# A change to a kernel

A Trainium2 kernel in raw Bass. Each change is traced through the code before it is run; then its result is given, and at the end why.

## The inputs

From the reference program:

~~~python
kernel_name = 'mk_decoder_postln_d1_seqx_r4_8301c0'
~~~

The reference program's inputs, by name, type and shape:

~~~text
x: float32 [2, 1024, 256]
ctx_1024: float32 [2, 77, 256]
mask_SxS2_bf1: bool [1024, 77]
L0_attn_w_qkv: float32 [256, 768]
L0_attn_w_proj: float32 [256, 256]
L0_xattn_Wq: float32 [256, 256]
L0_xattn_bq: float32 [256]
L0_xattn_Wk: float32 [256, 256]
L0_xattn_bk: float32 [256]
L0_xattn_Wv: float32 [256, 256]
L0_xattn_bv: float32 [256]
L0_xattn_Wo: float32 [256, 256]
L0_xattn_bo: float32 [256]
L0_ffn_w1_w: float32 [1024, 256]
L0_ffn_w1_s: float32 [1024]
L0_ffn_w2_w: float32 [1024, 256]
L0_ffn_w2_s: float32 [1024]
L0_ffn_h1_w: float32 [1024, 1024]
L0_ffn_h1_s: float32 [1024]
L0_ffn_h2_w: float32 [1024, 1024]
L0_ffn_h2_s: float32 [1024]
L0_ffn_w3_w: float32 [256, 1024]
L0_ffn_w3_s: float32 [256]
~~~

## The kernel

This version passes the check below. Parts that the changes do not touch are left out, as marked.

~~~python
from contextlib import ExitStack
import numpy as np
import concourse.bass as bass
from concourse import mybir
F32 = mybir.dt.float32
F32R = mybir.dt.float32r
BF16 = mybir.dt.bfloat16
U8 = mybir.dt.uint8
U32 = mybir.dt.uint32
I32 = mybir.dt.int32
ALU = mybir.AluOpType
ACT = mybir.ActivationFunctionType
AXX = mybir.AxisListType.X
P = 128
BATCH, T, D, H, HID, CTX = 2, 1024, 256, 16, 1024, 77
DH = D // H
NT = T // P
KD = D // P
KH = HID // P
NP = H // 2
NG = H // 4
SLOT = 64
MROW = 3 * DH
VW = DH + 1
VROW = H * VW + 16
CP = CTX + 1
CHUNK = 512
NC = T // CHUNK
SCALE = DH ** -0.5
EPS = 1e-5
NEG = -3.0e38
QKBUF = 5
FW = [KD * HID, KD * HID, KH * HID, KH * HID, KH * D]
FO = [sum(FW[:i]) for i in range(6)]
PIECES = 32
PW = FO[5] // PIECES
LOWBITS = 0xFFF
UNITS = [(hh, qt, half) for qt in range(NT) for half in range(1 + qt // 4) for hh in (1, 0)]
NU = len(UNITS)
STEPS = [(g, c, kb) for g in range(NG) for c in range(NC) for kb in range(4 * c + 4)]
LAST = len(STEPS)
NS = LAST // NG
CHUNKS = [(g, c) for g, c, kb in STEPS if kb == 0]
CHUNK_END = [1 + max(s for s in range(LAST) if STEPS[s][:2] == gc) for gc in CHUNKS]
def on_diagonal(s):
    return STEPS[s][2] >= 4 * STEPS[s][1]
def pair_base(p):
    return NS * (p // 2) - (6 if p % 2 == 0 else 0)
def stage_step(p):
    return pair_base(p) - 13
def turn_step(p, i):
    return pair_base(p) - 12 + i
def max_step(p, u):
    return pair_base(p) - 8 + u // 4
def rows_step(p):
    return pair_base(p) - 2
def y_step(n):
    return CHUNK_END[n] + (1 if n % 2 == 0 else 2)
FIRST_STEP = stage_step(0)
FINAL_STEP = y_step(2 * NG - 1)
SHARED = 6
def check_steps(n):
    first = max_step(NP - 1, NU - 1) + 1
    return first + n * (LAST - first) // PIECES
def norm_step(t):
    return (y_step(2 * NG - 2) if t < NT // 2 else FINAL_STEP - NT // 2) + 1 + t
ROUNDS = []
for _s in range(FIRST_STEP, FINAL_STEP + 1):
    ROUNDS += [("turn", p, i) for p in range(NP) for i in range(4) if turn_step(p, i) == _s]
    ROUNDS += [("rows", p, 0) for p in range(NP) if rows_step(p) == _s]
    ROUNDS += [("y", n, 0) for n in range(2 * NG) if y_step(n) == _s]
    if _s == 0:
        EARLY = len(ROUNDS)
ROUND_AT = {r: n for n, r in enumerate(ROUNDS)}
XSTAGE, XTURN, XMAX, XROWS = 8, 7, 6, 5
XLAST = NC * NG
XROUNDS = []
for _s in range(-XSTAGE, XLAST + 2):
    XROUNDS += [("turn", _s + XTURN, i) for i in range(2) if 0 <= _s + XTURN < NP]
    XROUNDS += [("rows", _s + XROWS, 0)] if 0 <= _s + XROWS < NP else []
    XROUNDS += [("y", _s - 2, 0)] if 0 <= _s - 2 < XLAST else []
    if _s == 0:
        XEARLY = len(XROUNDS)
XROUND_AT = {r: n for n, r in enumerate(XROUNDS)}
XUNITS = [(0, 3), (3, 3), (6, 2)]
XSHARED = 3 * XMAX
XNORM = NG + 2
FFN_STEP = XNORM + NT // 2 + 3
FFN_BANKS = 6
def norm_bank(k, what, t):
    if k == 0:
        if t < NT // 2:
            return {"yt": 0, "proj": 1, "xt": 0, "q": 1}[what]
        return {"yt": 0, "proj": 2, "xt": 4, "q": 6}[what] + t % 2
    return {"yt": 0, "proj": 1, "xt": 0}[what] + (6 if t >= NT // 2 else 0)
def norm_stages(k, s):
    first = [XNORM + t if k else norm_step(t) for t in range(NT)]
    lags = {"yt": 0, "proj": 1, "xt": 3} | ({} if k else {"q": 4})
    return [(what, t) for what, lag in lags.items() for t in range(NT) if first[t] + lag == s]
def bank_before(k, what, t):
    uses = [u for s in range(norm_step(NT - 1) + 5) for u in norm_stages(k, s)]
    uses = [u for u in uses[:uses.index((what, t))] if norm_bank(k, *u) == norm_bank(k, what, t)]
    return uses[-1] if uses else None
def decoder_layer(nc, a):
    with ExitStack() as ctx:
        def sb(name, shape, dt):
            return ctx.enter_context(nc.sbuf_tensor(name, shape, dt))
        ffn_w = sb("ffn_w", [P, FO[5]], F32)
        w_qkv = sb("w_qkv", [P, KD, 3 * D], F32)
        w_proj = sb("w_proj", [P, KD, D], F32)
        w_q = sb("w_q", [P, KD, D], F32)
        w_o = sb("w_o", [P, KD, D], F32)
        bias_q = sb("bias_q", [P, D], F32)
        bias_k = sb("bias_k", [P, D], F32)
        bias_v = sb("bias_v", [P, D], F32)
        bias_o = sb("bias_o", [P, D], F32)
        scale_w3 = sb("scale_w3", [P, D], F32)
        scales = sb("scales", [P, 4, KH], F32)
        cos_t = sb("cos_t", [P, NT, DH], F32)
        sin_t = sb("sin_t", [P, NT, DH], F32)
        ident = sb("ident", [P, P], F32)
        ident_bf = sb("ident_bf", [P, P], BF16)
        causal_bf = sb("causal_bf", [P, P], BF16)
        ones = sb("ones", [P, 1], F32)
        minus_half = sb("minus_half", [P, 1], F32)
        xmask_bias = sb("xmask_bias", [P, NT, CP], BF16)
        xmask_t = sb("xmask_t", [P, T], BF16)
        kx_t = sb("kx_t", [P, NP, 2 * CP], F32R)
        vx = sb("vx", [P, VROW], F32)
        tok = sb("tok", [P, NT, D], F32)
        low_bits = sb("low_bits", [P, PW], U32)
        low_max = sb("low_max", [P, 1], F32)
        low_any = sb("low_any", [1, 1], I32)
        max_raw = sb("max_raw", [P, 2, 2, 2, NT], F32)
        max_split = sb("max_split", [P, 2, 2, 2, NT], F32R)
        max_rows = sb("max_rows", [32, 2, P], F32R)
        recip = sb("recip", [P, 16], F32)
        stats = sb("stats", [P, 2, 6], F32)
        mean_var = sb("mean_var", [P, 2, 2], F32)
        var_eps = sb("var_eps", [P, 2, 1], F32)
        rstd = sb("rstd", [P, 2, 1], F32)
        arena = (nc.sbuf_base + 31) // 32 * 32
        def at(name, shape, dt, offset):
            return nc.alloc_sbuf_tensor_at(name, shape, dt, offset=arena + offset)
        O_V, O_QK, O_STAGE, O_T = 0, 9216, 25600, 33792
        O_P = O_T + QKBUF * 8192
        O_Y = O_P + 16384
        v_sb = at("v_sb", [P, NT, VROW], F32, O_V)
        qk_tok = at("qk_tok", [P, 2, NP, NT, 2 * DH], F32, O_QK)
        x_tok = at("x_tok", [P, NT, D], F32, O_T + 3 * 8192)
        stage = [at(f"stage_{n}", [P, NT * 2, 4, DH], F32R, O_STAGE + 4096 * i)
                 for i, n in enumerate("qk")]
        turned = [[at(f"{n}_t{b}", [P, T], F32R, O_T + 8192 * b + 4096 * i) for i, n in enumerate("qk")]
                  for b in range(QKBUF)]
        x_t = at("x_t", [P, KD, T], F32, O_T + 8192 * (QKBUF - 1))
        prob = [at(f"prob{i}", [P, CHUNK], F32, O_P + 2048 * i) for i in range(8)]
        y_sb = at("y_sb", [P, CHUNK], F32, O_Y)
        rope_a = [at(f"rope_a{i}", [P, CHUNK], F32, O_P + 2048 * i) for i in range(2)]
        rope_b = [at(f"rope_b{i}", [P, CHUNK], F32, O_P + 4096 + 2048 * i) for i in range(2)]
        w_kv = at("w_kv", [P, 2, KD, D], F32, O_P + 8192)
        ctx_t = at("ctx_t", [P, KD, CTX], F32, O_P + 12288)
        kx_tok = at("kx_tok", [P, NP, 2, DH], F32, O_P + 13312)
        y_t = [at(f"y_t{i}", [P, KD, P], F32, O_T + 4 * 8192 + 1024 * i) for i in range(2)]
        x1_t = [at(f"x1_t{i}", [P, KD, P], F32, O_T + 4 * 8192 + 2048 + 1024 * i) for i in range(2)]
        resid = [at(f"resid{i}", [P, D], F32, O_T + 4 * 8192 + 4096 + 1024 * i) for i in range(2)]
        qx_t = [at(f"qx_t{i}", [P, T], F32R, O_T + 4096 * i if i < 6 else O_QK + 8192 + 4096 * (i - 6)) for i in range(NP)]
        xmask_u8 = at("xmask_u8", [P, NT, CTX], U8, O_T)
        xmask_t_u8 = at("xmask_t_u8", [CTX, T], U8, O_T + 4096)
        x_hl = [at(f"x_{n}", [P, KD, T], F32R, 8192 * i) for i, n in enumerate(("hi", "lo"))]
        hid = [[at(f"hid{b}_{n}", [P, KH, CHUNK], F32R, 25600 + 32768 * b + 16384 * i)
                for i, n in enumerate(("hi", "lo"))] for b in range(2)]
        act_raw = [at(f"act_raw{i}", [P, CHUNK], F32, 16384 + 2048 * i) for i in range(3)]
        silu_sb = at("silu_sb", [P, CHUNK], F32, 22528)
        resid_f = [at(f"resid_f{i}", [P, D], F32, O_Y + 1024 * i) for i in range(2)]
        bank = [ctx.enter_context(nc.psum_tensor(f"bank{i}", [P, CHUNK], F32)) for i in range(8)]
        def sem(name):
            return ctx.enter_context(nc.semaphore(name))
        w_in, mask_in, ffn_scratch_in, ffn_in = sem("w_in"), sem("mask_in"), sem("ffn_scratch_in"), sem("ffn_in")
        qkv_in = sem("qkv_in")
        set_pool, set_dve = sem("set_pool"), sem("set_dve")
        names = """next_in x_in filled qk_mm v_mm rope_mul rope_add v_evac
            ctx_mm ctx_add ctx_stage ctx_lo ctx_turn ctx_evac
            stage_hi stage_lo round_mm turn_evac rows_evac rows_in0 rows_in1 y_norm
            max_mm max_red max_op score_mm exp_done select_done av_done y_evac
            check_op flag_mm flag_set
            yt_mm yt_evac proj_mm ln_add ln_stats ln_aggr ln_eps ln_rstd ln_done xt_mm xt_evac
            q_mm q_add bo_add x_lo
            xstage_hi xstage_lo xround_mm xturn_evac xrows_evac xrows_in0 xrows_in1 xy_norm
            xmax_mm xmax_red xmax_op xscore_mm xexp_done xmask_dve xmask_pool xav_done xy_evac
            ffn_mm ffn_act ffn_gate act_hi act_lo ffn_out out_done""".split()
        S = {n: sem(n) for n in names}
        first, last = S[names[0]].num, S[names[-1]].num
        assert last - first == len(names) - 1
        def load_sequence(sp, b, arrived):
            sp.dma_start(x_t[:], a["x_t"][bass.ds(b, 1)].rearrange("o (k p) t -> p (o k) t", p=P)).then_inc(arrived, 16)
            sp.dma_start(ctx_t[:], a["ctx_t"][bass.ds(b, 1)].rearrange("o (k p) t -> p (o k) t", p=P)).then_inc(arrived, 16)
            for i, n in enumerate(("w_k", "w_v")):
                sp.dma_start(w_kv[:, i], a[n].rearrange("(k p) n -> p k n", p=P)).then_inc(arrived, 16)
        with nc.Block() as block:
            @block.sync
            def _(sp):
                sp.dma_start(xmask_u8[:], a["mask"].rearrange("(t p) k -> p t k", p=P)).then_inc(mask_in, 16)
                sp.dma_start(xmask_t_u8[:], a["mask_t"]).then_inc(mask_in, 16)
                load_sequence(sp, 0, qkv_in)
                sp.dma_start(w_qkv[:], a["w_qkv"].rearrange("(k p) n -> p k n", p=P)).then_inc(qkv_in, 16)
                sp.dma_start(cos_t[:], a["cos"]).then_inc(qkv_in, 16)
                sp.dma_start(sin_t[:], a["sin"]).then_inc(qkv_in, 16)
            @block.gpsimd
            def _(pool):
                pool.memset(ident[:], 0.0).then_inc(set_pool, 1)
                pool.memset(ident_bf[:], 0.0).then_inc(set_pool, 1)
                pool.memset(causal_bf[:], 0.0).then_inc(set_pool, 1)
                pool.memset(ones[:], 1.0).then_inc(set_pool, 1)
                pool.memset(minus_half[:], -0.5).then_inc(set_pool, 1)
                pool.memset(kx_t[:].bitcast(F32), 0.0).then_inc(set_pool, 1)
                pool.memset(vx[:], 1.0).then_inc(set_pool, 1)
                pool.wait_ge(set_pool, 7)
                for m in (ident, ident_bf):
                    pool.affine_select(out=m[:], in_=m[:], compare_op=ALU.not_equal, fill=1.0, base=0,
                                       pattern=[[-1, P]], channel_multiplier=1).then_inc(set_pool, 1)
                pool.affine_select(out=causal_bf[:], in_=causal_bf[:], compare_op=ALU.is_ge, fill=NEG, base=0,
                                   pattern=[[-1, P]], channel_multiplier=1).then_inc(set_pool, 1)
            @block.vector
            def _(dve):
                dve.memset(xmask_bias[:], 0.0).then_inc(set_dve, 1)
                dve.wait_ge(mask_in, 32)
                dve.wait_ge(set_dve, 1)
                dve.tensor_scalar(xmask_bias[:, :, 0:CTX], xmask_u8[:], 1.0, -NEG, ALU.subtract,
                                  ALU.mult).then_inc(set_dve, 1)
                dve.tensor_copy(xmask_t[0:CTX], xmask_t_u8[:]).then_inc(set_dve, 1)
        with nc.Fori(0, BATCH) as b:
            with nc.Block() as block:
                build_sequence(nc, block, b, dict(locals()), S)
            nc.all_engine_barrier(sems_to_clear=range(first, last + 1))
def build_sequence(nc, block, b, L, S):
    a = L["a"]
    bank, ident, tok, turned, stage, prob = (L[k] for k in ("bank", "ident", "tok", "turned", "stage", "prob"))
    x_t, qk_tok, x_tok, v_sb, y_sb, kx_t, vx = (L[k] for k in ("x_t", "qk_tok", "x_tok", "v_sb", "y_sb", "kx_t", "vx"))
    w_kv, ctx_t, kx_tok = L["w_kv"], L["ctx_t"], L["kx_tok"]
    max_raw, max_split, max_rows, recip = L["max_raw"], L["max_split"], L["max_rows"], L["recip"]
    y_t, x1_t, resid, resid_f, qx_t = L["y_t"], L["x1_t"], L["resid"], L["resid_f"], L["qx_t"]
# ... lines 242 to 245 left out
    A_BANK, S_BANK, Y_BANK, R_BANK = bank[0:2], bank[2:6], bank[6], bank[7]
    def round_bank(n, early):
        return Y_BANK if n < early and n % 2 else R_BANK
    def qkt(p, which):
        return turned[p % QKBUF][which]
    def unit_bank(n):
        return bank[n % SHARED] if n < 2 * NU else A_BANK[n % 2]
    def x_unit_bank(n):
        return bank[n % SHARED] if n < XSHARED else A_BANK[n % 2]
    def v_window(v, h):
        return v[:, VW * h:VW * h + 32]
    def consumer(rounds, n, prefix):
        kind = rounds[n][0]
        count = sum(r[0] == kind for r in rounds[:n + 1])
        name = {"turn": "turn_evac", "rows": "rows_evac", "y": "y_norm"}[kind]
        return S[prefix + name], count * (2 if kind == "y" else 1)
    def w_view(i, dtype):
        n = D if i == 4 else HID
        v = ffn_w[:, FO[i]:FO[i + 1]]
        return (v if dtype is F32 else v.bitcast(dtype)).rearrange("p (k n) -> p k n", n=n)
    @block.sync
    def _(sp):
        with sp.If(b == 0):
# ... lines 269 to 275 left out
            sp.wait_ge(ffn_scratch_in, 16 * 5)
            for i, name in enumerate(("w1", "w2", "h1", "h2", "w3")):
                sp.dma_start(w_view(i, F32), a["scratch_" + name].rearrange("(k p) n -> p k n", p=P)).then_inc(ffn_in, 16)
        for p in range(NP):
            if p == 6:
                sp.wait_ge(S["score_mm"], 4 * NS * 2)
                sp.dma_start(x_tok[:], a["x"][bass.ds(b, 1)].rearrange("o (t p) n -> p (o t) n", p=P)).then_inc(S["x_in"], 16)
            sp.wait_ge(S["rows_evac"], p + 1)
            sp.wait_ge(S["turn_evac"], 4 * p + 4)
            sp.wait_ge(S["max_mm"], NU * (p + 1))
            for hh in range(2):
                for r in range(2):
# ... lines 288 to 309 left out
    def _(pe):
        mm = pe.matmul
        def project_qkv(t):
            if t >= 2:
                pe.wait_ge(S["rope_mul"], 3 * (t - 1))
                pe.wait_ge(S["v_evac"], t - 1)
            qk, v = bank[2 + t % 2], bank[4 + t % 2]
            xs = x_t[:, :, P * t:P * (t + 1)]
            for k in range(KD):
                i = mm(qk[:], xs[:, k], L["w_qkv"][:, k, 0:2 * D], start=k == 0, stop=k == KD - 1)
            i.then_inc(S["qk_mm"], 1)
            for k in range(KD):
                i = mm(v[:, 0:D], xs[:, k], L["w_qkv"][:, k, 2 * D:3 * D], start=k == 0, stop=k == KD - 1)
            i.then_inc(S["v_mm"], 1)
        def project_ctx():
            for i in range(2):
                for k in range(KD):
                    m = mm(bank[i][0:CTX, 0:D], ctx_t[:, k], w_kv[:, i, k], start=k == 0, stop=k == KD - 1)
                m.then_inc(S["ctx_mm"], 1)
        def turn_ctx(j):
            if j == 0:
                pe.wait_ge(S["ctx_stage"], 3)
            for q in range(4):
                m = pe.transpose(bank[j][:, P * q:P * q + CTX], ctx_pair(4 * j + q), ident[0:CTX, 0:CTX])
            m.then_inc(S["ctx_turn"], 1)
        def ctx_pair(p):
            return stage[1][0:CTX, 2 * p:2 * p + 2].rearrange("p h a e -> p (h a e)").bitcast(F32)
        def use_round(rounds, at, key, prefix):
            n, early = at[key], XEARLY if prefix else EARLY
            if n >= 1 and n >= early:
                pe.wait_ge(*consumer(rounds, n - 1, prefix))
            if 2 <= n <= early:
                pe.wait_ge(*consumer(rounds, n - 2, prefix))
            return round_bank(n, early)
        def values_bank_free(rounds, early, prefix):
            pe.wait_ge(*consumer(rounds, early - 1, prefix))
            pe.wait_ge(*consumer(rounds, early - 2, prefix))
        def turn(p, i):
            if i == 0:
                pe.wait_ge(S["stage_hi"], 2 * (p + 1))
                pe.wait_ge(S["stage_lo"], 2 * (p + 1))
            out = use_round(ROUNDS, ROUND_AT, ("turn", p, i), "")
            st = stage[i // 2][:].bitcast(F32)
            for q in range(4):
                t = 4 * (i % 2) + q
                m = pe.transpose(out[:, P * q:P * (q + 1)], st[:, 2 * t:2 * t + 2].rearrange("p h a e -> p (h a e)"), ident[:])
            m.then_inc(S["round_mm"], 1)
        def max_unit(p, u):
            n = NU * p + u
            if u == 0:
                pe.wait_ge(S["turn_evac"], 4 * (p + 1))
            ahead = SHARED if p < 2 else 2
            if n >= ahead:
                pe.wait_ge(S["max_red"], n - ahead + 1)
            hh, qt, half = UNITS[u]
            k0, k1 = CHUNK * half, min(CHUNK * (half + 1), P * (qt + 1))
            out, r = unit_bank(n), slice(SLOT * hh, SLOT * (hh + 1))
            diagonal = k1 == P * (qt + 1)
            m = mm(out[:, 0:k1 - k0], qkt(p, 0)[r, P * qt:P * (qt + 1)], qkt(p, 1)[r, k0:k1], start=True, stop=not diagonal)
            if diagonal:
                m = mm(out[:, k1 - k0 - P:k1 - k0], L["ident_bf"][:], L["causal_bf"][:], start=False, stop=True)
            m.then_inc(S["max_mm"], 1)
        def rows(p):
            pe.wait_ge(S["max_op"], 3 * (p + 1))
            out = use_round(ROUNDS, ROUND_AT, ("rows", p, 0), "")
            src = max_split[:, p % 2].rearrange("p h r t -> p (h r t)").bitcast(F32)
            pe.transpose(out[0:32, 0:P], src, ident[:]).then_inc(S["round_mm"], 1)
        def y_turn(n):
            pe.wait_ge(S["y_evac"], n + 1)
            use_round(ROUNDS, ROUND_AT, ("y", n, 0), "")
            for i in range(4):
                m = pe.transpose(R_BANK[:, P * i:P * (i + 1)], y_sb[:, P * i:P * (i + 1)], ident[:])
            m.then_inc(S["round_mm"], 1)
        def score(s, j):
            g, c, kb = STEPS[s]
            if s % NS == 0 and j == 0:
                pe.wait_ge(S["rows_in0"], 64 * (g + 1))
                pe.wait_ge(S["rows_in1"], 64 * (g + 1))
            q0 = max(0, kb - 4 * c) * P
            if s:
                pe.wait_ge(S["exp_done"], 4 * (s - 1) + j + 1)
            elif j == 0:
                pe.wait_ge(S["max_red"], 2 * NU)
            p, r = 2 * g + j // 2, slice(SLOT * (j % 2), SLOT * (j % 2 + 1))
            mm(S_BANK[j][:, 0:CHUNK - q0], qkt(p, 1)[r, P * kb:P * (kb + 1)],
               qkt(p, 0)[r, CHUNK * c + q0:CHUNK * (c + 1)], start=True, stop=True).then_inc(S["score_mm"], 1)
        def values(s):
            g, c, kb = STEPS[s]
            pe.wait_ge(S["exp_done"], 4 * s + 4)
            diag = max(0, kb - 4 * c) if kb >= 4 * c else 0
            if on_diagonal(s):
                pe.wait_ge(S["select_done"], 4 * sum(on_diagonal(i) for i in range(s + 1)))
            n = CHUNKS.index((g, c))
            if s == 0:
# ... lines 404 to 407 left out
            for j in range(4):
                m = mm(Y_BANK[32 * j:32 * (j + 1), q0:CHUNK], v_window(v_sb[:, kb], 4 * g + j),
                       prob[4 * (s % 2) + j][:, 0:CHUNK - q0], start=kb == 0, stop=kb == 4 * c + 3)
            m.then_inc(S["av_done"], 1)
        def norm_out(k, what, t):
            before = bank_before(k, what, t)
            if before:
                n = NT * k + before[1] + 1
                pe.wait_ge(S[{"yt": "yt_evac", "proj": "ln_add", "xt": "xt_evac", "q": "q_add"}[before[0]]], n)
                if k and before[0] == "xt":
                    pe.wait_ge(S["x_lo"], before[1] + 1)
            return bank[norm_bank(k, what, t)]
        def y_to_features(k, t):
            if t == 0:
                pe.wait_ge(S["xy_norm" if k else "y_norm"], 8 if k else 14)
                pe.wait_ge(S["xmax_red" if k else "max_red"], (3 if k else NU) * NP)
            if t == NT // 2:
                pe.wait_ge(S["xy_norm" if k else "y_norm"], 16)
                pe.wait_ge(S["xy_evac" if k else "exp_done"], XLAST if k else 4 * LAST)
            out = norm_out(k, "yt", t)
            for i in range(KD):
                m = pe.transpose(out[:, P * i:P * (i + 1)], tok[:, t, P * i:P * (i + 1)], ident[:])
            m.then_inc(S["yt_mm"], 1)
        def project_out(k, t):
            pe.wait_ge(S["yt_evac"], NT * k + t + 1)
            out = norm_out(k, "proj", t)
            for i in range(KD):
                m = mm(out[:, 0:D], y_t[t % 2][:, i], L["w_o" if k else "w_proj"][:, i], start=i == 0, stop=i == KD - 1)
            m.then_inc(S["proj_mm"], 1)
        def x_to_features(k, t):
            pe.wait_ge(S["ln_done"], NT * k + t + 1)
            out = norm_out(k, "xt", t)
            for i in range(KD):
                m = pe.transpose(out[:, P * i:P * (i + 1)], tok[:, t, P * i:P * (i + 1)], ident[:])
            m.then_inc(S["xt_mm"], 1)
        def project_q(t):
            pe.wait_ge(S["xt_evac"], t + 1)
            out = norm_out(0, "q", t)
            if t == NT // 2:
                pe.wait_ge(S["y_evac"], 2 * NG)
            for i in range(KD):
                m = mm(out[:, 0:D], x1_t[t % 2][:, i], L["w_q"][:, i], start=i == 0, stop=i == KD - 1)
            m.then_inc(S["q_mm"], 1)
        def norm_products(k, s, which):
            for what, t in norm_stages(k, s):
                if what == "yt" and what in which:
                    y_to_features(k, t)
                if what == "proj" and what in which:
                    project_out(k, t)
                if what == "xt" and what in which:
                    x_to_features(k, t)
                if what == "q" and what in which:
                    project_q(t)
        def x_turn(p, i):
            if i == 0:
                pe.wait_ge(S["xstage_lo"], p + 1)
                pe.wait_ge(S["xstage_hi"], p + 1)
            out = use_round(XROUNDS, XROUND_AT, ("turn", p, i), "x")
            st = stage[0][:].bitcast(F32)
            for q in range(4):
                t = 4 * i + q
                m = pe.transpose(out[:, P * q:P * (q + 1)], st[:, 2 * t:2 * t + 2].rearrange("p h a e -> p (h a e)"), ident[:])
            m.then_inc(S["xround_mm"], 1)
        def x_max(p, u):
            n = 3 * p + u
            if u == 0:
                pe.wait_ge(S["xturn_evac"], 2 * (p + 1))
            ahead = SHARED if n < XSHARED else 2
            if n >= ahead:
                pe.wait_ge(S["xmax_red"], n - ahead + 1)
            t0, nt = XUNITS[u]
            out = x_unit_bank(n)[:, 0:2 * CP * nt]
            mask = L["xmask_bias"][:, t0:t0 + nt].unsqueeze(2).to_broadcast([P, nt, 2, CP])
            mm(out.rearrange("p (t h k) -> p t h k", h=2, k=CP), L["ident_bf"][:], mask, start=True, stop=False)
            for i in range(nt):
                t = t0 + i
                m = mm(out[:, 2 * CP * i:2 * CP * (i + 1)], qx_t[p][:, P * t:P * (t + 1)], kx_t[:, p], start=False, stop=i == nt - 1)
            m.then_inc(S["xmax_mm"], 1)
        def x_rows(p):
            pe.wait_ge(S["xmax_op"], 2 * (p + 1))
            out = use_round(XROUNDS, XROUND_AT, ("rows", p, 0), "x")
            src = max_split[:, p % 2].rearrange("p h r t -> p (h r t)").bitcast(F32)
            pe.transpose(out[0:32, 0:P], src, ident[:]).then_inc(S["xround_mm"], 1)
        def x_scores(s):
            c, g = divmod(s, NG)
            if c == 0:
                pe.wait_ge(S["xrows_in0"], 64 * (g + 1))
                pe.wait_ge(S["xrows_in1"], 64 * (g + 1))
            if s == 0:
                pe.wait_ge(S["xmax_red"], XSHARED)
            for j in range(4):
                if s:
                    pe.wait_ge(S["xexp_done"], 4 * (s - 1) + j + 1)
                p, hh = 2 * g + j // 2, j % 2
                r = slice(SLOT * hh, SLOT * (hh + 1))
                mm(S_BANK[j][0:CTX, :], kx_t[r, p, CP * hh:CP * hh + CTX],
                   qx_t[p][r, CHUNK * c:CHUNK * (c + 1)], start=True, stop=True).then_inc(S["xscore_mm"], 1)
        def x_values(s):
            g = s % NG
            if s == 0:
                values_bank_free(XROUNDS, XEARLY, "x")
            pe.wait_ge(S["xmask_dve"], 2 * s + 2)
            pe.wait_ge(S["xmask_pool"], 2 * s + 2)
            if s:
                pe.wait_ge(S["xy_evac"], s)
            for j in range(4):
                m = mm(Y_BANK[32 * j:32 * (j + 1), :], v_window(vx[0:CTX], 4 * g + j),
                       prob[4 * (s % 2) + j][0:CTX, :], start=True, stop=True)
            m.then_inc(S["xav_done"], 1)
        def x_y_turn(n):
            pe.wait_ge(S["xy_evac"], n + 1)
            use_round(XROUNDS, XROUND_AT, ("y", n, 0), "x")
            for i in range(4):
                m = pe.transpose(R_BANK[:, P * i:P * (i + 1)], y_sb[:, P * i:P * (i + 1)], ident[:])
            m.then_inc(S["xround_mm"], 1)
        def group_free(c, n):
            q = 36 * c + n - FFN_BANKS
            if q < 0:
                return
            c, n = q // 36, q % 36
            if n < 16 and n % 2 == 0:
                pe.wait_ge(S["ffn_act"], 24 * c + n // 2 + 1)
            elif n < 16:
                pe.wait_ge(S["ffn_gate"], 8 * c + n // 2 + 1)
            elif n < 32:
                pe.wait_ge(S["ffn_act"], 24 * c + n - 16 + 8 + 1)
            else:
                pe.wait_ge(S["ffn_out"], 4 * c + n - 32 + 1)
        def ffn(exact):
            dt = F32R if exact else F32
            def view(ap):
                return ap if exact else ap.bitcast(F32)
            for c in range(NC):
                tokens = slice(CHUNK * c, CHUNK * (c + 1))
                pe.wait_ge(S["xt_evac"], NT + 4 * (c + 1))
                pe.wait_ge(S["x_lo"], 4 * (c + 1))
                for m in range(KH):
                    for i in range(2):
                        n = 2 * m + i
                        group_free(c, n)
                        out = bank[(36 * c + n) % FFN_BANKS]
                        for k in range(KD):
                            for part in range(2):
                                o = mm(out[:], w_view(i, dt)[:, k, P * m:P * (m + 1)], view(x_hl[part][:, k, tokens]),
                                       start=k + part == 0, stop=(k, part) == (KD - 1, 1))
                        o.then_inc(S["ffn_mm"], 1)
                    if c == 0:
                        norm_products(1, FFN_STEP + m, ("yt", "proj", "xt"))
                for layer in range(2):
                    src = hid[layer]
                    for m in range(KH):
                        n = 16 + 8 * layer + m
                        group_free(c, n)
                        out = bank[(36 * c + n) % FFN_BANKS]
                        for k in range(KH):
                            if m == 0:
                                pe.wait_ge(S["act_hi"], 24 * c + 8 * layer + k + 1)
                                pe.wait_ge(S["act_lo"], 24 * c + 8 * layer + k + 1)
                            for part in range(2):
                                o = mm(out[:], w_view(2 + layer, dt)[:, k, P * m:P * (m + 1)], view(src[part][:, k]),
                                       start=k + part == 0, stop=(k, part) == (KH - 1, 1))
                        o.then_inc(S["ffn_mm"], 1)
                for i in range(4):
                    n = 32 + i
                    group_free(c, n)
                    out = bank[(36 * c + n) % FFN_BANKS]
                    for k in range(KH):
                        if i == 0:
                            pe.wait_ge(S["act_hi"], 24 * c + 16 + k + 1)
                            pe.wait_ge(S["act_lo"], 24 * c + 16 + k + 1)
                        for part in range(2):
                            o = mm(out[:, 0:D], view(hid[0][part][:, k, P * i:P * (i + 1)]), w_view(4, dt)[:, k],
                                   start=k + part == 0, stop=(k, part) == (KH - 1, 1))
                    o.then_inc(S["ffn_mm"], 1)
        pe.wait_ge(set_pool, 10)
        pe.wait_ge(set_dve, 3)
        pe.wait_ge(qkv_in, 16 * 7)
        for t in range(NT):
            project_qkv(t)
            if t == 1:
                project_ctx()
            if t == 5:
                turn_ctx(0)
            if t == 6:
                turn_ctx(1)
        pe.wait_ge(S["v_evac"], NT)
        pe.wait_ge(S["rope_mul"], 3 * NT)
        pe.wait_ge(S["ctx_evac"], 4)
        pe.wait_ge(w_in, 16 * 9)
        for s in range(FIRST_STEP, norm_step(NT - 1) + 5):
            units = [(p, u) for p in range(NP) for u in range(NU) if max_step(p, u) == s]
            for j in range(4):
                if 0 <= s < LAST:
                    score(s, j)
                for unit in units[j:j + 1]:
                    max_unit(*unit)
                for kind, i, k in ROUNDS:
                    if kind == "turn" and j == 1 and turn_step(i, k) == s:
                        turn(i, k)
                    if kind == "rows" and j == 1 and rows_step(i) == s:
                        rows(i)
                    if kind == "y" and j == 3 and y_step(i) == s:
                        y_turn(i)
            norm_products(0, s, ("yt", "proj"))
            if 0 <= s - 1 < LAST:
                values(s - 1)
            norm_products(0, s, ("xt", "q"))
        with pe.If(b == 0):
            pe.wait_ge(S["check_op"], PIECES + 3)
            pe.wait_ge(S["q_add"], NT)
            mm(Y_BANK[0:1, 0:1], low_max[:], L["ones"][:], start=True, stop=True).then_inc(S["flag_mm"], 1)
            pe.wait_ge(S["flag_set"], 1)
        pe.wait_ge(S["q_add"], NT)
        for s in range(-XSTAGE, FFN_STEP):
            if 0 <= s + XTURN < NP:
                x_turn(s + XTURN, 0)
            if 0 <= s < XLAST:
                x_scores(s)
            if 0 <= s + XTURN < NP:
                x_turn(s + XTURN, 1)
            if 0 <= s + XMAX < NP:
                for u in range(3):
                    x_max(s + XMAX, u)
            if 0 <= s + XROWS < NP:
                x_rows(s + XROWS)
            if 0 <= s - 1 < XLAST:
                x_values(s - 1)
            if 0 <= s - 2 < XLAST:
                x_y_turn(s - 2)
            norm_products(1, s, ("yt", "proj", "xt"))
        pe.wait_ge(ffn_in, 16 * 5)
        with pe.register("low_bits_any") as found:
            pe.reg_load(found, low_any[0:1, 0:1])
            with pe.If_eq(found, 0):
                ffn(exact=True)
            with pe.If_ne(found, 0):
                ffn(exact=False)
    @block.scalar
    def _(act):
        def evac_round(rounds, at, key, prefix, out, name, rows=P, columns=CHUNK):
            act.wait_ge(S[prefix + "round_mm"], at[key] + 1)
            src = round_bank(at[key], XEARLY if prefix else EARLY)[0:rows, 0:columns]
            act.activation(out, src, ACT.Copy).then_inc(S[prefix + name], 1)
        def v_evac(t):
            act.wait_ge(S["v_mm"], t + 1)
            if t == 0:
                act.wait_ge(S["filled"], 3)
            act.activation(v_sb[:, t, 0:H * VW].rearrange("p (h w) -> p h w", w=VW)[:, :, 0:DH],
                           bank[4 + t % 2][:, 0:D].rearrange("p (h e) -> p h e", e=DH), ACT.Copy).then_inc(S["v_evac"], 1)
        def ctx_evac(j):
            act.wait_ge(S["ctx_turn"], j + 1)
            for hh in range(2):
                r = slice(SLOT * hh, SLOT * (hh + 1))
                act.activation(kx_t[r, 4 * j:4 * j + 4, CP * hh:CP * hh + CTX],
                               bank[j][r].rearrange("p (q k) -> p q k", k=P)[:, :, 0:CTX], ACT.Copy).then_inc(S["ctx_evac"], 1)
        def turn_evac(p, i):
            if p >= QKBUF:
                act.wait_ge(S["score_mm"], 4 * NS * ((p - QKBUF) // 2 + 1))
            c = CHUNK * (i % 2)
            evac_round(ROUNDS, ROUND_AT, ("turn", p, i), "", qkt(p, i // 2)[:, c:c + CHUNK], "turn_evac")
        def rows_evac(p):
            if p >= 2:
                act.wait_ge(S[f"rows_in{p % 2}"], 64 * (p // 2))
            evac_round(ROUNDS, ROUND_AT, ("rows", p, 0), "", max_rows[:, p % 2], "rows_evac", 32, P)
        def exps(s, heads):
            g, c, kb = STEPS[s]
            n = CHUNK - max(0, kb - 4 * c) * P
            if s >= 2 and heads[0] == 0:
                act.wait_ge(S["av_done"], s - 1)
            for j in heads:
                act.wait_ge(S["score_mm"], 4 * s + j + 1)
                act.activation(prob[4 * (s % 2) + j][:, 0:n], S_BANK[j][:, 0:n], ACT.Exp, scale=SCALE).then_inc(S["exp_done"], 1)
        def yt_evac(k, t):
            n = NT * k + t
            act.wait_ge(S["yt_mm"], n + 1)
            if n >= 2:
                act.wait_ge(S["proj_mm"], n - 1)
            else:
                act.wait_ge(S["score_mm"], 4 * NS * (NG - 1))
            act.activation(y_t[t % 2][:], bank[norm_bank(k, "yt", t)][:, 0:D].rearrange("p (k n) -> p k n", k=KD), ACT.Copy).then_inc(S["yt_evac"], 1)
        def xt_evac(k, t):
            act.wait_ge(S["xt_mm"], NT * k + t + 1)
            if k == 0 and t >= 2:
                act.wait_ge(S["q_mm"], t - 1)
            out = x_hl[0][:, :, P * t:P * (t + 1)] if k else x1_t[t % 2][:]
            act.activation(out, bank[norm_bank(k, "xt", t)][:, 0:D].rearrange("p (k n) -> p k n", k=KD), ACT.Copy).then_inc(S["xt_evac"], 1)
        def norm_evacs(k, s):
            for what, t in norm_stages(k, s):
                if what == "yt":
                    yt_evac(k, t)
                if what == "xt":
                    xt_evac(k, t)
        def x_exps(s):
            if s >= 2:
                act.wait_ge(S["xav_done"], s - 1)
            for j in range(4):
                act.wait_ge(S["xscore_mm"], 4 * s + j + 1)
                act.activation(prob[4 * (s % 2) + j][0:CTX], S_BANK[j][0:CTX, :], ACT.Exp, scale=SCALE).then_inc(S["xexp_done"], 1)
        act.wait_ge(set_pool, 10)
        for t in range(NT):
            v_evac(t)
            if t == 5:
                ctx_evac(0)
            if t == 6:
                ctx_evac(1)
        act.wait_ge(S["rope_add"], NT)
        for s in range(FIRST_STEP, norm_step(NT - 1) + 5):
            if 0 <= s < LAST:
                exps(s, (0, 1))
            for kind, i, j in ROUNDS:
                if kind == "turn" and turn_step(i, j) == s:
                    turn_evac(i, j)
                if kind == "rows" and rows_step(i) == s:
                    rows_evac(i)
            if 0 <= s < LAST:
                exps(s, (2, 3))
            norm_evacs(0, s)
        act.wait_ge(S["q_mm"], NT)
        act.wait_ge(S["ln_done"], NT)
        for s in range(-XSTAGE, FFN_STEP):
            if 0 <= s + XTURN < NP:
                evac_round(XROUNDS, XROUND_AT, ("turn", s + XTURN, 0), "x", qx_t[s + XTURN][:, 0:CHUNK], "turn_evac")
            if 0 <= s < XLAST:
                x_exps(s)
            if 0 <= s + XTURN < NP:
                evac_round(XROUNDS, XROUND_AT, ("turn", s + XTURN, 1), "x", qx_t[s + XTURN][:, CHUNK:T], "turn_evac")
            if 0 <= s + XROWS < NP:
                p = s + XROWS
                if p >= 2:
                    act.wait_ge(S[f"xrows_in{p % 2}"], 64 * (p // 2))
                else:
                    act.wait_ge(S[f"rows_in{p % 2}"], 64 * NG)
                evac_round(XROUNDS, XROUND_AT, ("rows", p, 0), "x", max_rows[:, p % 2], "rows_evac", 32, P)
            if s == XNORM:
                act.wait_ge(S["xstage_lo"], NP)
                act.wait_ge(S["xstage_hi"], NP)
            norm_evacs(1, s)
        for c in range(NC):
            for m in range(KH):
                act.wait_ge(S["ffn_mm"], 36 * c + 2 * m + 1)
                if c or m:
                    act.wait_ge(S["ffn_gate"], 8 * c + m)
                act.activation(silu_sb[:], bank[(36 * c + 2 * m) % FFN_BANKS][:], ACT.Silu, scale=scales[:, 0, m:m + 1]).then_inc(S["ffn_act"], 1)
                if c == 0:
                    norm_evacs(1, FFN_STEP + m)
            for layer in range(2):
                for m in range(KH):
                    r = 24 * c + 8 + 8 * layer + m
                    n = 36 * c + 16 + 8 * layer + m
                    act.wait_ge(S["ffn_mm"], n + 1)
                    act.wait_ge(S["act_hi"], r - 2)
                    act.wait_ge(S["act_lo"], r - 2)
                    act.activation(act_raw[r % 3][:], bank[n % FFN_BANKS][:], ACT.Gelu, scale=scales[:, 2 + layer, m:m + 1]).then_inc(S["ffn_act"], 1)
    @block.vector
    def _(dve):
        tt = dve.tensor_tensor
        def rope(t):
            dve.wait_ge(S["qk_mm"], t + 1)
            if t >= 2:
                dve.wait_ge(S["rope_add"], t - 1)
            x = bank[2 + t % 2][:].rearrange("p (h e) -> p h e", e=DH)
            ra, rb = (r[t % 2][:].rearrange("p (h e) -> p h e", e=DH) for r in (L["rope_a"], L["rope_b"]))
            cos, sin = (L[n][:, t].unsqueeze(1).to_broadcast([P, 2 * H, DH]) for n in ("cos_t", "sin_t"))
            h = DH // 2
            tt(ra, x, cos, ALU.mult).then_inc(S["rope_mul"], 1)
            tt(rb[:, :, 0:h], x[:, :, h:DH], sin[:, :, 0:h], ALU.mult).then_inc(S["rope_mul"], 1)
            tt(rb[:, :, h:DH], x[:, :, 0:h], sin[:, :, h:DH], ALU.mult).then_inc(S["rope_mul"], 1)
        def ctx_add():
            dve.wait_ge(S["ctx_mm"], 1)
            tt(kx_tok[0:CTX].rearrange("p a h e -> p (a h e)"), bank[0][0:CTX, 0:D], L["bias_k"][0:CTX], ALU.add).then_inc(S["ctx_add"], 1)
            dve.wait_ge(S["ctx_mm"], 2)
            tt(vx[0:CTX, 0:H * VW].rearrange("p (h w) -> p h w", w=VW)[:, :, 0:DH],
               bank[1][0:CTX, 0:D].rearrange("p (h e) -> p h e", e=DH),
               L["bias_v"][0:CTX].rearrange("p (h e) -> p h e", e=DH), ALU.add).then_inc(S["ctx_add"], 1)
            dve.wait_ge(S["ctx_add"], 1)
            dve.wait_ge(S["filled"], 3)
            k = kx_tok[0:CTX].rearrange("p a h e -> p (a h) e")
            st = stage[1][0:CTX]
            for i, part in enumerate((0, 2)):
                dve.tensor_copy(st[:, :, part], k).then_inc(S["ctx_stage"], 1)
            dve.wait_ge(S["ctx_stage"], 2)
# ... lines 789 to 804 left out
        def reduce_unit(p, u):
            n = NU * p + u
            hh, qt, half = UNITS[u]
            if u == 0 and p >= 2:
                dve.wait_ge(S["max_op"], 3 * (p - 1))
            dve.wait_ge(S["max_mm"], n + 1)
            k = min(CHUNK, P * (qt + 1) - CHUNK * half)
            dve.tensor_reduce(max_raw[:, p % 2, hh, half, qt:qt + 1], unit_bank(n)[:, 0:k], AXX, ALU.max).then_inc(S["max_red"], 1)
        def split_max(p):
            raw, sp = max_raw[:, p % 2], max_split[:, p % 2]
            dve.wait_ge(S["max_red"], NU * (p + 1))
            tt(raw[:, :, 0, 4:NT], raw[:, :, 0, 4:NT], raw[:, :, 1, 4:NT], ALU.max).then_inc(S["max_op"], 1)
            dve.wait_ge(S["max_op"], 3 * p + 1)
            if p >= 2:
                dve.wait_ge(S["round_mm"], ROUND_AT[("rows", p - 2, 0)] + 1)
            dve.tensor_scalar(sp[:, :, 0], raw[:, :, 0], -1.0, None, ALU.mult).then_inc(S["max_op"], 1)
            dve.wait_ge(S["max_op"], 3 * p + 2)
            dve.scalar_tensor_tensor(out=sp[:, :, 1], in0=raw[:, :, 0], scalar=-1.0, in1=sp[:, :, 0].bitcast(F32),
                                     op0=ALU.mult, op1=ALU.subtract).then_inc(S["max_op"], 1)
        def y_evac(n, x=""):
            if n:
                at, rounds = (XROUND_AT, "xround_mm") if x else (ROUND_AT, "round_mm")
                dve.wait_ge(S[rounds], at[("y", n - 1, 0)] + 1)
            dve.wait_ge(S[x + "av_done"], n + 1 if x else CHUNK_END[n])
            dve.tensor_copy(y_sb[:], Y_BANK[:]).then_inc(S[x + "y_evac"], 1)
        def y_norm(n, x=""):
            at = XROUND_AT if x else ROUND_AT
            dve.wait_ge(S[x + "round_mm"], at[("y", n, 0)] + 1)
            g, c = (n % NG, n // NG) if x else CHUNKS[n]
            y = R_BANK[:].rearrange("p (i j e) -> p i j e", i=4, j=4)
            rc = recip[:].rearrange("p (i j o) -> p i j o", i=4, j=4)
            if n:
                dve.wait_ge(S[x + "y_norm"], 2 * n)
            dve.reciprocal(rc, y[:, :, :, DH:DH + 1]).then_inc(S[x + "y_norm"], 1)
            dve.wait_ge(S[x + "y_norm"], 2 * n + 1)
            out = tok[:, 4 * c:4 * c + 4, 4 * DH * g:4 * DH * (g + 1)].rearrange("p i (j e) -> p i j e", e=DH)
            tt(out, y[:, :, :, 0:DH], rc.to_broadcast([P, 4, 4, DH]), ALU.mult).then_inc(S[x + "y_norm"], 1)
        def check_piece(n):
            with dve.If(b == 0):
              if n == 0:
                dve.wait_ge(ffn_in, 16 * 5)
              dve.wait_ge(S["check_op"], n + 1)
              tt(low_bits[:], low_bits[:], ffn_w[:, PW * n:PW * (n + 1)].bitcast(U32), ALU.bitwise_or).then_inc(S["check_op"], 1)
        def ln_stats(n, xr):
            dve.wait_ge(S["ln_add"], n + 1)
            dve.bn_stats(stats[:, n % 2], xr).then_inc(S["ln_stats"], 1)
            dve.wait_ge(S["ln_stats"], n + 1)
            dve.bn_aggr(mean_var[:, n % 2], stats[:, n % 2]).then_inc(S["ln_aggr"], 1)
        def ln_finish(n, xr):
            dve.wait_ge(S["ln_rstd"], n + 1)
            dve.wait_ge(S["ln_aggr"], n + 1)
            dve.tensor_scalar(tok[:, n % NT], xr, mean_var[:, n % 2, 0:1], rstd[:, n % 2], ALU.subtract, ALU.mult).then_inc(S["ln_done"], 1)
        def residual(k, t):
            n = NT * k + t
            dve.wait_ge(S["proj_mm"], n + 1)
            if n >= 2:
                dve.wait_ge(S["ln_done"], n - 1)
            dve.wait_ge(S["bo_add"] if k else S["x_in"], t + 1 if k else 16)
            tt(resid[t % 2][:], bank[norm_bank(k, "proj", t)][:, 0:D], x_tok[:, t], ALU.add).then_inc(S["ln_add"], 1)
            ln_stats(n, resid[t % 2][:])
        def q_add(t):
            dve.wait_ge(S["q_mm"], t + 1)
            tt(qk_tok[:, 0, :, t], bank[norm_bank(0, "q", t)][:, 0:D].rearrange("p (a e) -> p a e", a=NP),
               L["bias_q"][:].rearrange("p (a e) -> p a e", a=NP), ALU.add).then_inc(S["q_add"], 1)
        def x_stage_hi(p):
            if p:
                dve.wait_ge(S["xround_mm"], XROUND_AT[("turn", p - 1, 1)] + 1)
            else:
                dve.wait_ge(S["q_add"], NT)
            src = qk_tok[:, 0, p].rearrange("p t (h e) -> p (t h) e", h=2).unsqueeze(2).to_broadcast([P, 2 * NT, 2, DH])
            dve.tensor_copy(stage[0][:, :, 0:2], src).then_inc(S["xstage_hi"], 1)
        def x_reduce(p, u):
            n = 3 * p + u
            if u == 0:
                if p >= 2:
                    dve.wait_ge(S["xmax_op"], 2 * (p - 1))
            dve.wait_ge(S["xmax_mm"], n + 1)
            t0, nt = XUNITS[u]
            src = x_unit_bank(n)[:, 0:2 * CP * nt].rearrange("p (t h k) -> p t h k", h=2, k=CP)[:, :, :, 0:CTX]
            dst = max_raw[:, p % 2, :, 0, t0:t0 + nt].rearrange("p h t -> p t h")
            dve.tensor_reduce(dst, src, AXX, ALU.max).then_inc(S["xmax_red"], 1)
        def x_split_max(p):
            raw, sp = max_raw[:, p % 2], max_split[:, p % 2]
            dve.wait_ge(S["xmax_red"], 3 * (p + 1))
            if p >= 2:
                dve.wait_ge(S["xround_mm"], XROUND_AT[("rows", p - 2, 0)] + 1)
            dve.tensor_scalar(sp[:, :, 0], raw[:, :, 0], -1.0, None, ALU.mult).then_inc(S["xmax_op"], 1)
            dve.wait_ge(S["xmax_op"], 2 * p + 1)
            dve.scalar_tensor_tensor(out=sp[:, :, 1], in0=raw[:, :, 0], scalar=-1.0, in1=sp[:, :, 0].bitcast(F32),
                                     op0=ALU.mult, op1=ALU.subtract).then_inc(S["xmax_op"], 1)
        def x_mask(s):
            for j in range(2):
                dve.wait_ge(S["xexp_done"], 4 * s + j + 1)
                pr = prob[4 * (s % 2) + j][0:CTX]
                tt(pr, pr, L["xmask_t"][0:CTX, CHUNK * (s // NG):CHUNK * (s // NG + 1)], ALU.mult).then_inc(S["xmask_dve"], 1)
        def input_lo(t):
            dve.wait_ge(S["xt_evac"], NT + t + 1)
            sl = slice(P * t, P * (t + 1))
            tt(x_hl[1][:, :, sl], bank[norm_bank(1, "xt", t)][:, 0:D].rearrange("p (k n) -> p k n", k=KD),
               x_hl[0][:, :, sl].bitcast(F32), ALU.subtract).then_inc(S["x_lo"], 1)
        def norm_work(k, s):
            for what, t in norm_stages(k, s):
                if what == "proj":
                    residual(k, t)
            for what, t in norm_stages(k, s - 1):
                if what == "proj":
                    ln_finish(NT * k + t, resid[t % 2][:])
            for what, t in norm_stages(k, s):
                if what == "q":
                    q_add(t)
                if what == "xt" and k:
                    input_lo(t)
        def hi_part(r, dst):
            dve.tensor_copy(dst, act_raw[r % 3][:]).then_inc(S["act_hi"], 1)
# ... lines 919 to 925 left out
        for s in range(FIRST_STEP, norm_step(NT - 1) + 5):
# ... lines 927 to 929 left out
            for p in range(NP):
                for u in range(NU):
                    if max_step(p, u) == s:
                        reduce_unit(p, u)
                if max_step(p, NU - 1) == s:
                    split_max(p)
            for n in range(PIECES):
                if check_steps(n) == s:
                    check_piece(n)
            for n in range(2 * NG):
                if y_step(n) == s:
                    y_norm(n)
# ... lines 942 to 944 left out
        with dve.If(b == 0):
            dve.wait_ge(S["check_op"], PIECES + 1)
            dve.tensor_scalar(low_bits[:], low_bits[:], LOWBITS, None, ALU.bitwise_and).then_inc(S["check_op"], 1)
            dve.wait_ge(S["check_op"], PIECES + 2)
            dve.tensor_reduce(low_max[:], low_bits[:], AXX, ALU.max).then_inc(S["check_op"], 1)
            dve.wait_ge(S["flag_mm"], 1)
            dve.tensor_copy(low_any[:], Y_BANK[0:1, 0:1]).then_inc(S["flag_set"], 1)
# ... lines 952 to 1000 left out
    def _(pool):
# ... lines 1002 to 1006 left out
        def rope_add(t):
            pool.wait_ge(S["rope_mul"], 3 * (t + 1))
            out = qk_tok[:, :, :, t].rearrange("p a b e -> p (a b) e")
            ra, rb = (r[t % 2][:].rearrange("p (a e) -> p a e", a=2 * NP) for r in (L["rope_a"], L["rope_b"]))
            pt(out, ra, rb, ALU.add).then_inc(S["rope_add"], 1)
        def stage_lo(p):
            for i in range(2):
                pool.wait_ge(S["stage_hi"], 2 * p + i + 1)
                src = qk_tok[:, i, p].rearrange("p t (h e) -> p (t h) e", h=2)
                pt(stage[i][:, :, 1 if i else 2], src, stage[i][:, :, 0].bitcast(F32), ALU.subtract).then_inc(S["stage_lo"], 1)
        def select(s):
            if not on_diagonal(s):
                return
            for j in range(4):
                pool.wait_ge(S["exp_done"], 4 * s + j + 1)
                pr = prob[4 * (s % 2) + j][:, 0:P]
                pool.affine_select(out=pr, in_=pr, compare_op=ALU.is_ge, fill=0.0, base=0,
                                   pattern=[[1, P]], channel_multiplier=-1).then_inc(S["select_done"], 1)
        def ln_rstd(n):
            pool.wait_ge(S["ln_aggr"], n + 1)
            if n >= 2:
                pool.wait_ge(S["ln_done"], n - 1)
            pool.tensor_scalar(var_eps[:, n % 2], mean_var[:, n % 2, 1:2], EPS, None, ALU.add).then_inc(S["ln_eps"], 1)
            pool.wait_ge(S["ln_eps"], n + 1)
            pt(rstd[:, n % 2], var_eps[:, n % 2], L["minus_half"][:], ALU.pow).then_inc(S["ln_rstd"], 1)
# ... lines 1032 to 1047 left out
        for s in range(-XSTAGE, FFN_STEP):
# ... lines 1049 to 1053 left out
            if 0 <= s < XLAST:
                for j in range(2, 4):
                    pool.wait_ge(S["xexp_done"], 4 * s + j + 1)
                    pr = prob[4 * (s % 2) + j][0:CTX]
                    pt(pr, pr, L["xmask_t"][0:CTX, CHUNK * (s // NG):CHUNK * (s // NG + 1)], ALU.mult).then_inc(S["xmask_pool"], 1)
            if 0 <= s - XNORM - 1 < NT:
                ln_rstd(NT + s - XNORM - 1)
# ... lines 1061 to 1070 left out
def rope_tables():
    half = DH // 2
    theta = (np.float32(1.0) / np.float32(10000.0) ** (np.arange(half, dtype=np.float32) / np.float32(half))).astype(np.float32)
    freqs = (np.arange(T, dtype=np.float32)[:, None] * theta[None, :]).astype(np.float32)
    cos = np.repeat(np.cos(freqs), 2, axis=-1).astype(np.float32)
    sin = np.repeat(np.sin(freqs), 2, axis=-1).astype(np.float32)
    sin[:, :half] *= -1
    return [np.ascontiguousarray(t.reshape(NT, P, DH).transpose(1, 0, 2)) for t in (cos, sin)]
def kernel(**inputs):
# ... lines 1080 to 1097 left out
    for name, arr in arrays.items():
        arr = np.ascontiguousarray(arr)
        feeds["in_" + name] = arr
        aps[name] = nc.dram_tensor("in_" + name, arr.shape, mybir.dt.from_np(arr.dtype), kind="ExternalInput").ap()
    for name in ("w1", "w2", "h1", "h2", "w3"):
        aps["scratch_" + name] = nc.dram_tensor("scratch_" + name, arrays[name].shape, F32).ap()
    aps["out"] = nc.dram_tensor("out_0", (BATCH, T, D), F32, kind="ExternalOutput").ap()
# ... lines 1105 to 1108 left out
~~~

## The check

Each version is built for the chip and then run in the instruction-level simulator with its race detector on. The run must end, and the outputs must be finite and agree with the reference within bounds. A version can fail by a data race, a semaphore race, a deadlock, NaN or inf, wrong values, a read of memory that it has not written, or a refusal by the build. The simulator fills memory that was never written with NaN and refuses most reads of bytes that still belong to an earlier tile.

## Change 1, to the kernel above

~~~diff
--- before.py
+++ after.py
@@ -44,16 +44,20 @@
 CHUNK_END = [1 + max(s for s in range(LAST) if STEPS[s][:2] == gc) for gc in CHUNKS]
 def on_diagonal(s):
     return STEPS[s][2] >= 4 * STEPS[s][1]
-def pair_base(p):
-    return NS * (p // 2) - (6 if p % 2 == 0 else 0)
+LEAD = 14
+def spread(group):
+    steps = range(NS * group - LEAD, NS * (group + 1) - LEAD)
+    widths = [CHUNK // P - max(0, STEPS[s % NS][2] - 4 * STEPS[s % NS][1]) for s in steps]
+    return [next(s for i, s in enumerate(steps) if sum(widths[:i + 1]) * 2 * NU > k * sum(widths)) for k in range(2 * NU)]
+SPREAD = [spread(g) for g in range(NG)]
+def max_step(p, u):
+    return SPREAD[p // 2][NU * (p % 2) + u]
+def turn_step(p, i):
+    return max_step(p, 0) - 4 + i
 def stage_step(p):
-    return pair_base(p) - 13
-def turn_step(p, i):
-    return pair_base(p) - 12 + i
-def max_step(p, u):
-    return pair_base(p) - 8 + u // 4
+    return turn_step(p, 0) - 1
 def rows_step(p):
-    return pair_base(p) - 2
+    return max_step(p, NU - 1) + 1
 def y_step(n):
     return CHUNK_END[n] + (1 if n % 2 == 0 else 2)
 FIRST_STEP = stage_step(0)
~~~

### Trace

1. The diff is one hunk, which changes schedule functions only.
 - `pair_base` goes; `LEAD = 14`, `spread`, `SPREAD` arrive.
 - `max_step(p, u)` now reads a table of 48 entries per group (two pairs of `NU` units). It moves the max matmuls on banks 0..5, their reductions, and `max_mm`/`max_red`.
 - `turn_step` is `max_step(p, 0) - 4 + i`, `stage_step` is one earlier. These move transposes on banks 6 and 7 and the staging of `stage`.
 - `rows_step` is `max_step(p, NU - 1) + 1`.
 - `FIRST_STEP`, `ROUNDS`, `EARLY` and `check_steps` follow. No shape, buffer or semaphore is renamed.

2. Constants. `UNITS` has 4 query tiles with one half and 4 with two, times two heads, so NU = 24. `STEPS` has 4 + 8 entries per group, so NS = 12 and LAST = 48. The old `u // 4` put exactly four units in each of six steps.

3. `spread(0)` by hand. Steps are -14..-3, and `s % 12` runs 10, 11, 0, 1, ..., 9. Widths by index 0..11 are 4,3,2,1,4,4,4,4,4,3,2,1, sum 36. In step order they are 2,1,4,3,2,1,4,4,4,4,4,3, with running sums 2,3,7,10,12,13,17,21,25,29,33,36. The condition is sum * 48 > k * 36, that is k < 4/3 of the sum.
 - -14: k = 0..2, 3 units.
 - -13: k = 3, 1 unit.
 - -12: k = 4..9, 6 units (9.33 > 9).
 - -11: 10..13, 4 units.
 - -10: 14, 15. -9: 16, 17.
 - -8: 18..22, 5 units.
 - -7: 23..27, 5 units.
 - -6: 28..33, 6 units.
 - -5: 34..38, 5 units. -4: 39..43, 5 units. -3: 44..47, 4 units.
 The total is 48, so every k gets a step and `next` never runs dry.

4. Does each consumer of the table cope with more than four units in a step? The vector engine loops `for u in range(NU): if max_step(p, u) == s: reduce_unit(p, u)`, so it issues all. The tensor engine builds `units` and then runs `for j in range(4)` with `for unit in units[j:j+1]: max_unit(*unit)`. That slice holds one element, at index j. Elements at index 4 and 5 are issued by no line. In group 0 the units never issued are k = 8, 9 (step -12), 22 (-8), 27 (-7), 32, 33 (-6), 38 and 43.

5. Does a missing unit stop anything at once? `max_unit` increments `max_mm` once per issued unit, while `reduce_unit` waits `max_mm >= n + 1` with n the unit's own number. After k = 0..7 the count is 8. Reduction 8 needs 9. Unit 10 supplies it: it waits `max_red >= 10 - 6 + 1 = 5`, which holds. So reduction 8 proceeds on bank 8 % 6 = 2, where unit 8 never wrote. This is not a stop yet.

6. Is reduction 8 or 9 a read of unwritten PSUM, or a conflict? It reads 512 columns of bank 2 (reduction 9: bank 3). `project_qkv` wrote all 512 columns of banks 2 and 3 by `qk = bank[2 + t % 2]`, and units 2 and 3 overwrote part. The bytes are written and stale. The next writer of bank 2 is unit 14, which waits `max_red >= 9`, so it comes after reduction 8. Neither NaN nor a race follows here. Reduction 22 reads bank 4, last filled by unit 16 (qt 6, half 0, 512 columns), also written. Its next writer, unit 28, waits `max_red >= 23`. Reduction 27 reads 256 columns of bank 3, filled by unit 21 with 512, and closes the same way.

7. How far can the deficit grow? With d units missing before n, reduction n needs the increment of a unit about n + d, and that unit waits `max_red >= n + d - 5`. Up to d = 5 both can be met.
 - Through step -7 the issued units are 0..26 without 8, 9 and 22: `max_mm` = 24. Reductions 0..23 can finish, `max_red` = 24, and `split_max(0)` gets its wait of 24.
 - Step -6, j = 0: unit 28 waits 23, met. j = 1: unit 29 waits 24, met.

8. Do the rounds around it hold up to there? `max_step(0, 23)` = -7, so `rows_step(0)` = -6, and `rows(0)` waits `max_op >= 3`, which `split_max(0)` gives in step -7. `max_step(1, 0)` = -7, so `turn(1, i)` is at -11..-8 and staging at -12, after `turn(0, 3)` at -15. `max_step(2, 0)` = -2 puts `turn(2, 0)` at -6, first in `ROUNDS` for that step; the engines that walk `ROUNDS` use the same order. The body of `stage_hi` is left out. Nothing printed stops these earlier.

9. Step -6 continued. After units 28 and 29, `max_mm` = 26, and reductions 24 and 25 follow. Unit 30 waits `max_red >= 25`; unit 31 waits 26. Both are met, and `max_mm` = 28. Units 32 and 33 are dropped.
 Step -5, j = 0: unit 34 has `ahead = SHARED` = 6, since p = 1 < 2, and waits `max_red >= 34 - 6 + 1 = 29`. The vector engine has 28 increments to use: reductions 0..27 finish and `max_red` = 28. Reduction 28 waits `max_mm >= 29`. That 29th increment belongs to unit 34 itself.

10. Can another increment release either side? `max_mm` is incremented only in `max_unit`, and `max_red` only in `reduce_unit`. Instructions on the tensor queue after the wait cannot pass it, because the wait sits on the issuing sequencer in program order. The cycle is closed: the tensor engine at unit 34, the vector engine at reduction 28. The numbers do not depend on timing.

11. Remaining places, briefly. `check_steps`: `max_step(7, 23)` = 33, so first = 34 and the pieces spread up to below 48, inside the loop. Buffers do not grow. The sync engine waits `max_mm >= 24` for p = 0, met at step -7, though by the wrong units; for p = 1 it needs 48, never reached. The wrong maxima of step 5 would matter only at the exponentials from step 0, beyond the stop at -5. Lines 242 to 245 are left out and cannot be judged.

12. Weighing. The stale reductions come first in time but are written and ordered, so they raise nothing by the printed waits. The cycle at step -5 of the first sequence is certain on every schedule and precedes any output. The forecast is a deadlock between unit 34 on the tensor engine and reduction 28 on the vector engine, caused by `units[j:j+1]` issuing at most four units per step.

Verdict before the run: it deadlocks (chance of passing: 2 in 100).

### Result

The version deadlocked.

~~~text
DeadlockException: Deadlock detected!
simulate(): machine quiescent with 76 timeline(s) still parked — deadlock:
  core 0 I-214: parked on SemWait { wait: SyncWait { sync_type: semaphore, id: 125, ant_name: Some("rows_evac"), wait_mode: sem_ge_imm, wait_value: Some(2), wait_reg: None }, receive_overhead_ns: 0 }
  core 0 I-4377: parked on SemWait { wait: SyncWait { sync_type: semaphore, id: 123, ant_name: Some("round_mm"), wait_mode: sem_ge_imm, wait_value: Some(11), wait_reg: None }, receive_overhead_ns: 8 }
  core 0 I-5406: parked on SemWait { wait: SyncWait { sync_type: semaphore, id: 129, ant_name: Some("max_mm"), wait_mode: sem_ge_imm, wait_value: Some(29), wait_reg: None }, receive_overhead_ns: 7 }
[cut]
~~~

## Trying a fix

Steps 4, 9 and 10 found it: `units[j:j + 1]` drops units beyond four, so the vector engine's `max_mm` 29 belongs to reduction 28. `round_mm` 11 awaits `turn(2, 1)`, behind unit 34; `rows_evac` 2 is pair 1's sync wait. The tensor line is cut. Four ordered slices must cover every unit.

~~~diff
--- before.py
+++ after.py
@@ -604,5 +604,5 @@
                 if 0 <= s < LAST:
                     score(s, j)
-                for unit in units[j:j + 1]:
+                for unit in units[len(units) * j // 4:len(units) * (j + 1) // 4]:
                     max_unit(*unit)
                 for kind, i, k in ROUNDS:
~~~

The slice bounds meet end to end from 0 to `len(units)`, so each unit is issued once and in the order of the reductions. From pair 2 on, each unit still waits until the unit two before it is reduced, and `turn(p, 3)` stays one step before `max_unit(p, 0)`. Rounds, `turned` reuse and `check_steps` also hold in the printed waits. The left-out staging and `y_evac` placement remain a small risk. Chance of passing: 92 in 100.

The patched version passed the check.

The run confirms that the one slice was the whole fault under this check, a chip run aside. The patch cures it: every unit is issued in order, and the spread of the change stays whole. It adds no wait. In steps with fewer than four units it also moves them to later slices: two now go at `j` = 1 and 3, not 0 and 1. The run brought out no fault in the left-out staging or `y_evac` lines.

## Why change 1 failed

The rule is that every work item whose completion is counted has to be issued once, in the order in which the consumer counts. The same slice stands in the passing kernel, where `max_step(p, u)` with `u // 4` gave each step that has units exactly four. A chip would hang too: the Trainium skill's page on debugging hangs names an unsatisfiable set of semaphore waits as a cause.

The trace in hindsight. The forecast was right, and by the real cause. Step 4 decided it by setting the one-element slice against the six-unit step; steps 9 and 10 carried it to the closed cycle, and the failing run settled the count of step 9. It also bears out the round order of step 8. That step left the unprinted body of `stage_hi` open, and the patched version ran through it. The stale reductions of steps 5 and 6 are a consequence of the same slice, which the patched version removes. The failing run stops before the wrong maxima they give could reach an output.

To carry over. When a change alters how many work items fall in one step, check every loop that issues them for a fixed capacity, such as a one-element slice in a four-trip loop. Then compare the total issued by the producer with the total the consumer waits for.
